# A change to a kernel

A Trainium2 kernel in raw Bass. Each change is traced through the code before it is run; then its result is given, and at the end why.

## The inputs

From the reference program:

~~~python
kernel_name = 'mk_vit_tower_d1_tok_img1024_r4_d382f7'
~~~

The reference program's inputs, by name, type and shape:

~~~text
x: float32 [16, 3, 96, 96]
L0_tok_W: float32 [256, 768]
L0_tok_b: float32 [256]
L0_attn_ln1_w: float32 [256]
L0_attn_ln1_b: float32 [256]
L0_attn_ln2_w: float32 [256]
L0_attn_ln2_b: float32 [256]
L0_attn_att_tmk: float32 [1, 1, 256]
L0_attn_att_tmv: float32 [1, 1, 256]
L0_attn_att_tmr: float32 [1, 1, 256]
L0_attn_time_decay: float32 [256]
L0_attn_time_first: float32 [256]
L0_attn_Wk: float32 [256, 256]
L0_attn_Wv: float32 [256, 256]
L0_attn_Wr: float32 [256, 256]
L0_attn_Wo: float32 [256, 256]
L0_attn_ffn_tmk: float32 [1, 1, 256]
L0_attn_ffn_tmr: float32 [1, 1, 256]
L0_attn_Wkey: float32 [1024, 256]
L0_attn_Wrec: float32 [256, 256]
L0_attn_Wval: float32 [256, 1024]
L0_ffn_w_gate: float32 [768, 256]
L0_ffn_w_up: float32 [768, 256]
L0_ffn_w_down: float32 [256, 768]
~~~

## The kernel

This version passes the check below. Parts that the changes do not touch are left out, as marked.

~~~python
import concourse.bass as bass
from concourse import mybir
from contextlib import ExitStack
P = 128
D = 256
FB = D // P
IMGS, TOK = 16, 36
NT = IMGS * TOK
PATCH = 3 * 16 * 16
PK = PATCH // P
WARM = 7
WARM_WKV = 9
WARM_MIX = 7
WARM3 = 3
WARM4, WARM5, WARM6 = 3, (6, 5, 2), 6
PIECES = 6
CH = 2
CI = IMGS // CH
CT = NT // CH
TP = TOK + 1
HK = 1024 // P
# ... lines 22 to 28 stand in the diff
ACT_SQ = (8, 7)
NQB = FF * D // P // QB
LN_EPS = 1e-5
NEG = -1e38
GAIN_TOP = 1e18
RND = 1.5 * 2.0 ** 23
WTOP = 1024.0
QMAX = 32767.0
TINY = 1e-12
VECS = ["L0_tok_b", "L0_attn_ln1_w", "L0_attn_ln1_b", "L0_attn_ln2_w", "L0_attn_ln2_b", "L0_attn_att_tmk",
        "L0_attn_att_tmv", "L0_attn_att_tmr", "L0_attn_time_decay", "L0_attn_time_first", "L0_attn_ffn_tmk",
        "L0_attn_ffn_tmr"]
def build(nc, patches_d, vecs_d, wtok_d, wk_d, wv_d, wr_d, wo_d, wrec_d, wkey_d, wval_d, wgate_d, wup_d,
          wdown_d, out_d):
    fp32, fp16 = mybir.dt.float32, mybir.dt.float16
    int16, uint16 = mybir.dt.int16, mybir.dt.uint16
    ALU = mybir.AluOpType
    ACT = mybir.ActivationFunctionType
    AX = mybir.AxisListType
    ctx = ExitStack()
    with ctx:
        def sb(name, *shape, dtype=fp32):
            return ctx.enter_context(nc.sbuf_tensor(name, list(shape), dtype))
        def sem(name):
            return ctx.enter_context(nc.semaphore(name))
        front = sb("front", P, PK * (NT + D))
        patches = front[:, 0:PK * NT].rearrange("p (c k t) -> p c k t", c=CH, k=PK)
        wtok = front[:, PK * NT:PK * (NT + D)].rearrange("p (k n) -> p k n", k=PK)
        hidden = front[:, 0:HK * NT].rearrange("p (k t) -> p k t", t=NT)
        vecs = sb("vecs", P, len(VECS), FB)
        wk, wv, wr, wo, wrec = (sb(n, P, FB, D) for n in ("wk", "wv", "wr", "wo", "wrec"))
        wkey = sb("wkey", P, FB, HK * P)
# ... lines 61 to 65 left out
        wgate, wup, wdown = (tuple(t[:, i, :].rearrange("p (k n) -> p k n", k=k) for t in (ffn_hi, ffn_lo))
                             for i, k in enumerate((FB, FB, FK)))
        tok_b, ln1_w, ln1_b, ln2_w, ln2_b, tmk, tmv, tmr, decay, first, ftmk, ftmr = (
# ... lines 69 to 84 left out
        wrow = sb("wrow", P, 3, FK)
        wrinv = sb("wrinv", P, 3, FK)
        h = sb("h", P, CH, FB, CT)
        dev = sb("dev", P, CH, FB, CT)
        sq = sb("sq", P, CH, FB, CT)
        lnr = sb("lnr", P, CH, 2, CT)
        x0 = sb("x0", P, CH, FB, CT)
        hn = sb("hn", P, CH, FB * CI, TP)
        dm, xk, xv, xr, tmp = (sb(n, P, CH, FB, CT) for n in ("dm", "xk", "xv", "xr", "tmp"))
# ... lines 94 to 104 left out
        def plain(i):
            return arena[:, i * PT:i * PT + FB * NT].rearrange("p (c b t) -> p c b t", c=CH, t=CT)
# ... lines 107 to 110 left out
        def big(i):
            return arena[:, i * FK * NT:(i + 1) * FK * NT].rearrange("p (k t) -> p k t", t=NT)
        gate, up, sig = big(0), big(1), big(2)
        def half(t, n, dtype):
            w = FK * NT // 2
            return t[:, n * w:(n + 1) * w].bitcast(dtype).rearrange("p (k t) -> p k t", t=NT)
        gate_q, sig_q = half(arena, 6, int16), half(arena, 7, uint16)
        up_q, silu_q = half(front, 0, int16), half(front, 1, int16)
        prod_q, prod_hi, prod_lo = half(arena, 6, int16), half(arena, 7, fp16), half(arena, 0, fp16)
# ... lines 120 to 122 left out
        drop = [rows(t)[:, j, :] for t in (xk, xv, xr) for j in range(2)]
        x_q = sb("x_q", P, CH, FB, CT, dtype=int16)
        x_hi = sb("x_hi", P, CH, FB, CT, dtype=fp16)
        x_lo = sb("x_lo", P, CH, FB, CT, dtype=fp16)
        wtok_mean = ffn_lo[:, 0, :].bitcast(fp32).rearrange("p (k n) -> p k n", k=PK)
        hmean = x_lo[:, :, :, :].rearrange("p c b t -> p (c b t)").bitcast(fp32).rearrange("p (c t) -> p c t", c=CH)
        mx = sb("mx", P, 5, FK)
# ... lines 130 to 137 left out
        ps = ctx.enter_context(nc.psum_tensor("ps", [P, 8, 512], fp32))
# ... lines 139 to 141 left out
        dma = {n: sem(n) for n in names}
        zeroed, const_ready, ident_ready = sem("zeroed"), sem("const_ready"), sem("ident_ready")
        wneg_ready, wseg_ready, floor_ready = sem("wneg_ready"), sem("wseg_ready"), sem("floor_ready")
        wo_sum_ready, wo_shift_ready = sem("wo_sum_ready"), sem("wo_shift_ready")
        wtok_sum_ready, wtok_ready, wtok_mean_ready = sem("wtok_sum_ready"), sem("wtok_ready"), sem("wtok_mean_ready")
        tok_mean_done, tok_mean_ready, tok_c_ready = sem("tok_mean_done"), sem("tok_mean_ready"), sem("tok_c_ready")
        hmean_done, hmean_ready = sem("hmean_done"), sem("hmean_ready")
        wo_mean_ready, wo_ready = sem("wo_mean_ready"), sem("wo_ready")
        omean_done, omean_ready, h3_ready = sem("omean_done"), sem("omean_ready"), sem("h3_ready")
        bmax_ready, bscale_ready, binv_ready = sem("bmax_ready"), sem("bscale_ready"), sem("binv_ready")
        wround_ready, wq_ready = sem("wround_ready"), sem("wq_ready")
        wrow_ready, wrinv_ready, brel_ready = sem("wrow_ready"), sem("wrinv_ready"), sem("brel_ready")
        wt_done, wt_hi_ready, wt_lo_ready = sem("wt_done"), sem("wt_hi_ready"), sem("wt_lo_ready")
        (tok_done, mean_done, var_done, k_done, v_done, r_done, o_done, rec_done, key_done, val_done) = (
            sem(n) for n in ("tok_done", "mean_done", "var_done", "k_done", "v_done", "r_done", "o_done",
                             "rec_done", "key_done", "val_done"))
        gate_done, up_done, down_done = sem("gate_done"), sem("up_done"), sem("down_done")
        h_ready, dev_ready, sq_ready, ln_ready, rstd_ready = (
            sem(n) for n in ("h_ready", "dev_ready", "sq_ready", "ln_ready", "rstd_ready"))
        h_dve_ready, dev_half_ready, sq_half_ready, fold_ready = (
            sem(n) for n in ("h_dve_ready", "dev_half_ready", "sq_half_ready", "fold_ready"))
        norm_ready, x0_ready, hn_ready, dm_ready, mix_ready = (
            sem(n) for n in ("norm_ready", "x0_ready", "hn_ready", "dm_ready", "mix_ready"))
        kp_ready, v_ready, abs_ready, ea_ready, soft_ready, logsig_ready, sig_r_ready = (
            sem(n) for n in ("kp_ready", "v_ready", "abs_ready", "ea_ready", "soft_ready", "logsig_ready",
                             "sig_r_ready"))
        pp_ready, first_ready, arg0_ready, arg1_ready, diff_ready, exp01_ready, gain_ready = (
            sem(n) for n in ("pp_ready", "first_ready", "arg0_ready", "arg1_ready", "diff_ready", "exp01_ready",
                             "gain_ready"))
        ev_ready, weight_ready, value_ready, den_ready, bonus_ready, num_ready = (
            sem(n) for n in ("ev_ready", "weight_ready", "value_ready", "den_ready", "bonus_ready", "num_ready"))
        rneg_ready, joint_ready, lnden_ready, rw_ready = (
            sem(n) for n in ("rneg_ready", "joint_ready", "lnden_ready", "rw_ready"))
        hx_ready, relu_ready, hid_ready, hid_dve_ready = (
            sem(n) for n in ("hx_ready", "relu_ready", "hid_ready", "hid_dve_ready"))
        gated_ready, h2_ready = sem("gated_ready"), sem("h2_ready")
# ... lines 178 to 196 stand in the diff
            if b is None:
                return t[:, c, :, :].rearrange("p b (i t) -> p (b i) t", t=TOK)
            return t[:, c, b, :].rearrange("p (i t) -> p i t", t=TOK)
        def now(t, c, b=None):
            return t[:, c, :, 1:TP] if b is None else t[:, c, b * CI:(b + 1) * CI, 1:TP]
        def before(t, c, b=None):
            return t[:, c, :, 0:TOK] if b is None else t[:, c, b * CI:(b + 1) * CI, 0:TOK]
        def run(t, c):
            return t[:, c, :, :].rearrange("p i t -> p (i t)")
        def bank(n, count=1):
            return ps[:, n, 0:CT] if count == 1 else ps[:, n:n + count, 0:CT]
        def twice(ap):
            return ap.unsqueeze(1).to_broadcast([P, FB, CT])
        TOKB, VAR1 = (0, 2), (6, 7)
        TOKMB, HMEANB = 5, (0, 1)
        KB, VB, RB = (0, 6), (2, 0), (4, 2)
        WTB = (0, 1, 4, 5, 0, 1, 0, 5, 4)
        OB, VAR2, RECB, KEYB, VALB = (4, 0), (7, 1), (4, 0), (2, 3), (6, 4)
        MEAN3, VAR3 = (6, 2), (7, 3)
        OMB = (7, 3)
        VAR = (VAR1, VAR2, VAR3)
        HALVED = ((0, 0), (1, 0), (2, 1))
        TILEB = (2, 3, 4, 5, 0, 1)
        MXB = 6
        GQ = {0: (gq_dve_ready, 1)}
        GQ.update({m: (gq_ready, j + 1) for j, m in enumerate(POOL_GQ)})
        block = ctx.enter_context(nc.Block())
        @block.sync
        def _(sp):
            for j in range(PIECES):
                sp.dma_start(wtok[:, j, :], wtok_d[:, j, :]).then_inc(dma["in_wtok%d" % j], 16)
# ... lines 228 to 239 left out
            for c in range(CH):
                for m in range(FB):
                    sp.wait_ge(out_ready, FB * c + m + 1)
                    sp.dma_start(out_d[:, m, c * CT:(c + 1) * CT], x0[:, c, m, :])\
# ... lines 244 to 246 left out
        def _(pool):
# ... lines 248 to 259 left out
            pool.wait_ge(floor_ready, 1)
            for c in range(CH):
                pool.wait_ge(kp_ready, c + 1)
                pool.tensor_tensor(kp[:, c, :, 0:1].rearrange("p (b i) t -> p b (i t)", b=FB),
                                   kp[:, c, :, 1:2].rearrange("p (b i) t -> p b (i t)", b=FB),
                                   floor[:, :].unsqueeze(2).to_broadcast([P, FB, CI]), ALU.add).then_inc(first_ready, 1)
            def to_int(dst, src, i, m, ready):
                pool.wait_ge(fac_ready, i + 1)
                pool.tensor_scalar(dst[:, m, :], src[:, m, :], fac[:, i:i + 1], 0.0, ALU.mult, ALU.add)\
                    .then_inc(ready, 1)
            steps = [0]
            def small(ins):
                steps[0] += 1
                ins.then_inc(part_ready, 1)
                pool.wait_ge(part_ready, steps[0])
            def col(i):
                return part[:, i:i + 1]
            def sigmoid_int(m):
                pool.wait_ge(sig_ready, m + 1)
                pool.tensor_scalar(sig_q[:, m, :], sig[:, m, :], 65536.0, 0.0, ALU.mult, ALU.add).then_inc(sigq_ready, 1)
            pool.wait_ge(fac_ready, 1)
            pool.tensor_scalar(least[:, 0:1], fac[:, 0:1], TINY, 0.0, ALU.mult, ALU.add).then_inc(least_ready, 1)
            to_int(gate_q, gate, 1, 1, gq_ready)
            sigmoid_int(0)
            to_int(gate_q, gate, 1, 2, gq_ready)
            small(pool.tensor_tensor(col(0), fac[:, 1:2], fac[:, 0:1], ALU.mult))
            pool.tensor_scalar(least[:, 1:2], col(0), TINY * 65536.0, 0.0, ALU.mult, ALU.add).then_inc(least_ready, 1)
            to_int(gate_q, gate, 1, 3, gq_ready)
            sigmoid_int(1)
            to_int(gate_q, gate, 1, 4, gq_ready)
            sigmoid_int(2)
# ... lines 291 to 307 stand in the diff
            small(pool.tensor_tensor(col(5), col(4), col(3), ALU.mult))
            small(pool.tensor_scalar(col(5), col(5), 1.0 / 65536.0, 0.0, ALU.mult, ALU.add))
            pool.wait_ge(fac_ready, 5)
            small(pool.tensor_tensor(col(6), col(5), isc[:, 4:5], ALU.mult))
            pool.tensor_scalar(out_sc[:, :], wrow[:, 2, 0:FB], col(6), 0.0, ALU.mult, ALU.add)\
                .then_inc(out_sc_ready, 1)
        @block.scalar
        def _(act):
            for j in range(PIECES):
                act.dma_start(patches[:, 0, j, :], patches_d[:, 0, j, :]).then_inc(dma["in_patch0_%d" % j], 16)
            act.dma_start(vecs[:, :, :], vecs_d).then_inc(dma["in_vecs"], 16)
            act.preload_act_table_set("natural_log_exp_and_others")
            act.wait_ge(const_ready, 3)
            for k in range(PK):
                act.wait_ge(wtok_sum_ready, k + 1)
                act.activation(wtok_mean[:, k, :], mean_w[:, :], ACT.Copy, scale=wtok_sum[:, k:k + 1])\
                    .then_inc(wtok_mean_ready, 1)
            act.wait_ge(dma["in_vecs"], 16)
            act.activation(wneg[:, :], decay, ACT.Exp).then_inc(wneg_ready, 1)
            act.wait_ge(tok_c_ready, 1)
            def embed(c, b):
                act.wait_ge(tok_done, FB * c + b + 1)
                act.activation(h[:, c, b, :], bank(TOKB[c] + b), ACT.Identity, bias=tok_c[:, b:b + 1],
                               scale=1.0 / D).then_inc(h_ready, 1)
            def square(n, c):
                if (n, c) == (0, 0):
                    for b in range(FB):
                        act.wait_ge(tok_done, b + 1)
                        act.activation(sq[:, 0, b, :], bank(TOKB[0] + b), ACT.Square, bias=tok_c[:, b:b + 1],
                                       scale=1.0 / D).then_inc((sq_half_ready, sq_ready)[b], 1)
                elif n == 0:
                    act.wait_ge(h_ready, FB)
                    act.activation(cols(sq, c), cols(h, c), ACT.Square).then_inc(sq_ready, 1)
                elif (n, c) in HALVED:
                    act.wait_ge(dev_half_ready, HALVED.index((n, c)))
# ... lines 343 to 348 left out
            def rstd(n, c):
# ... lines 350 to 352 left out
                if n == 0:
                    act.activation(lnr[:, c, 1, :], bank(VAR[n][c]), ACT.Ln, bias=eps2[:, :],
                                   scale=1.0 + LN_EPS).then_inc(ln_ready, 1)
# ... lines 356 to 359 left out
                act.activation(t, t, ACT.Exp, scale=-0.5).then_inc(rstd_ready, 1)
            def affine(n, c):
# ... lines 362 to 365 left out
                for b in range(FB):
                    act.activation(now(hn, c, b), imgs(tmp if n == 0 else xv, c, b), ACT.Identity,
                                   bias=o[:, b:b + 1], scale=w[:, b:b + 1]).then_inc(hn_ready, 1)
            def key_out(c):
                act.wait_ge(k_done, c + 1)
                act.activation(kp[:, c, :, 1:TP].rearrange("p (b i) t -> p b i t", b=FB),
                               bank(KB[c], 2).rearrange("p b (i t) -> p b i t", t=TOK), ACT.Copy).then_inc(kp_ready, 1)
            def value_out(c):
                act.wait_ge(v_done, c + 1)
                act.activation(cols(v, c), bank(VB[c], 2), ACT.Copy).then_inc(v_ready, 1)
            def centre_out():
                act.wait_ge(wo_shift_ready, 1)
                for k in range(FB):
                    act.activation(wo_mean[:, k, :], mean_w[:, :], ACT.Copy, scale=wo_sum[:, k:k + 1])\
# ... lines 380 to 386 left out
            def out_mean(c):
                act.wait_ge(omean_done, c + 1)
                act.activation(lnr[:, c, 1, :], bank(OMB[c]), ACT.Copy).then_inc(omean_ready, 1)
# ... lines 390 to 397 left out
            def soft_neg(c):
                act.wait_ge(r_done, FB * (c + 1))
                act.activation(cols(xr, c), bank(RB[c], 2), ACT.Relu, scale=-1.0).then_inc(rneg_ready, 1)
            def soft_exp(n, c):
                act.wait_ge(abs_ready, CH * n + c + 1)
                act.activation(cols(ea, c), cols(ea, c), ACT.Exp, scale=-1.0).then_inc(ea_ready, 1)
# ... lines 404 to 419 left out
            def weights_out(g0, g1):
                flat = ffn_hi[:, :, :].rearrange("p a b -> p (a b)")
                for g in range(g0, g1):
                    act.wait_ge(wt_done, g + 1)
                    act.activation(flat[:, g * 512:(g + 1) * 512], ps[:, WTB[g], :], ACT.Copy)\
                        .then_inc(wt_hi_ready, 1)
            def relu(c, m):
# ... lines 427 to 429 left out
                act.activation(hidden[:, m, c * CT:(c + 1) * CT], bank(KEYB[m % 2]), ACT.Relu)\
                    .then_inc(relu_ready, 1)
            def square_hidden(c, m):
                act.wait_ge(relu_ready, HK * c + m + 1)
                t = hidden[:, m, c * CT:(c + 1) * CT]
# ... lines 435 to 520 left out
            act.wait_ge(fac_ready, 1)
            act.activation(cols(x_q, 1), cols(dev, 1), ACT.Copy, scale=fac[:, 0:1]).then_inc(xq_act_ready, 1)
            out_mean(1)
            def evacuate(dst, i, done, ready, m):
                for c in range(CH):
                    act.wait_ge(done, CH * m + c + 1)
                    act.activation(dst[:, m, c * CT:(c + 1) * CT], bank(TILEB[(CH * m + c) % 6]), ACT.Copy,
                                   scale=wrow[:, i, m:m + 1]).then_inc(ready, 1)
            def to_int(dst, src, i, m, ready):
                act.activation(dst[:, m, :], src[:, m, :], ACT.Copy, scale=fac[:, i:i + 1]).then_inc(ready, 1)
            act.wait_ge(wrow_ready, 3 * 2)
            for m in range(FK):
                evacuate(gate, 0, gate_done, gate_ready, m)
            def gate_sigmoid(m):
                act.wait_ge(*GQ[m])
                act.activation(sig[:, m, :], gate_q[:, m, :], ACT.Sigmoid, scale=sc[:, 1:2]).then_inc(sig_ready, 1)
            def magnitude(dst, src, i, m, ready):
                act.activation(dst[:, m, :], src[:, m, :], ACT.Abs, scale=fac[:, i:i + 1]).then_inc(ready, 1)
            evacuate(up, 1, up_done, up_ready, 0)
            act.wait_ge(isc_ready, 2)
            act.activation(sc[:, 1:2], isc[:, 1:2], ACT.Copy, scale=isc[:, 0:1]).then_inc(sc_ready, 1)
            act.wait_ge(sc_ready, 1)
            gate_sigmoid(0)
            evacuate(up, 1, up_done, up_ready, 1)
            gate_sigmoid(1)
            evacuate(up, 1, up_done, up_ready, 2)
            gate_sigmoid(2)
            evacuate(up, 1, up_done, up_ready, 3)
            gate_sigmoid(3)
            evacuate(up, 1, up_done, up_ready, 4)
            evacuate(up, 1, up_done, up_ready, 5)
            gate_sigmoid(4)
# ... lines 553 to 569 stand in the diff
                dve.wait_ge(dma["in_ffn%d" % i], 16)
                w3 = ffn_raw[:, i, :].rearrange("p (n q) -> p n q", q=QB)
                dve.tensor_reduce(bmax[:, i, :], w3, AX.X, ALU.max, apply_absolute_value=True)\
                    .then_inc(bmax_ready, 1)
            def block_scales(i):
                dve.wait_ge(bmax_ready, i + 1)
                dve.tensor_scalar(bmax[:, i, :], bmax[:, i, :], 1.0 / 7.0, TINY, ALU.mult, ALU.max)\
                    .then_inc(bscale_ready, 1)
                dve.wait_ge(bscale_ready, i + 1)
                dve.reciprocal(binv[:, i, :], bmax[:, i, :]).then_inc(binv_ready, 1)
            def round_weights(i):
                w3 = ffn_raw[:, i, :].rearrange("p (n q) -> p n q", q=QB)
                q3 = ffn_int[:, :].rearrange("p (n q) -> p n q", q=QB)
                if i:
                    dve.wait_ge(wq_ready, i)
                dve.wait_ge(binv_ready, i + 1)
                dve.tensor_tensor(q3, w3, binv[:, i, :].unsqueeze(2).to_broadcast([P, NQB, QB]),
                                  ALU.mult).then_inc(wround_ready, 1)
            def row_scales(i):
                blocks = FK if i < 2 else FB
                s3 = bmax[:, i, :].rearrange("p (m n) -> p m n", m=blocks)
                dve.wait_ge(bscale_ready, i + 1)
                dve.tensor_reduce(wrow[:, i, 0:blocks], s3, AX.X, ALU.max).then_inc(wrow_ready, 1)
                dve.wait_ge(wrow_ready, 2 * i + 1)
                dve.reciprocal(wrinv[:, i, 0:blocks], wrow[:, i, 0:blocks]).then_inc(wrinv_ready, 1)
                dve.wait_ge(wrinv_ready, i + 1)
                dve.scalar_tensor_tensor(s3, s3, WTOP, wrinv[:, i, 0:blocks].unsqueeze(2)
                                         .to_broadcast([P, blocks, NQB // blocks]), ALU.mult, ALU.mult)\
                    .then_inc(brel_ready, 1)
                dve.tensor_scalar(wrow[:, i, 0:blocks], wrow[:, i, 0:blocks], 1.0 / WTOP, None, ALU.mult)\
                    .then_inc(wrow_ready, 1)
# ... lines 601 to 607 left out
            def weights_low(g0, g1):
                flat, low = (t[:, :, :].rearrange("p a b -> p (a b)") for t in (ffn_hi, ffn_lo))
                for g in range(g0, g1):
                    s = slice(g * 512, (g + 1) * 512)
                    dve.wait_ge(wt_hi_ready, g + 1)
                    dve.tensor_tensor(low[:, s], ps[:, WTB[g], :], flat[:, s], ALU.subtract)\
                        .then_inc(wt_lo_ready, 1)
            def local_max(c):
                dve.wait_ge(norm_ready, 2 * CH + c + 1)
                dve.tensor_reduce(mx[:, 0, c:c + 1], cols(dev, c), AX.XY, ALU.max, apply_absolute_value=True)\
                    .then_inc(mx_ready, 1)
# ... lines 619 to 623 left out
            def centre_weights(j):
                dve.wait_ge(dma["in_wtok%d" % j], 16)
                dve.tensor_reduce(wtok_sum[:, j:j + 1], wtok[:, j, :], AX.X, ALU.add).then_inc(wtok_sum_ready, 1)
                dve.wait_ge(wtok_sum_ready, j + 1)
                dve.tensor_scalar(wtok[:, j, :], wtok[:, j, :], float(D), wtok_sum[:, j:j + 1], ALU.mult, ALU.subtract)\
                    .then_inc(wtok_ready, 1)
            def centre_bias():
# ... lines 631 to 633 left out
                dve.tensor_scalar(tok_c[:, :], tok_b, tok_mean[:, 0:1], None, ALU.subtract).then_inc(tok_c_ready, 1)
            def deviation(c):
                dve.wait_ge(mean_done, c + 1)
                if (2, c) in HALVED:
                    dve.tensor_tensor(dev[:, c, 0, :], h[:, c, 0, :], bank(MEAN3[c]), ALU.subtract)\
                        .then_inc(dev_half_ready, 1)
                    dve.tensor_tensor(dev[:, c, 1, :], h[:, c, 1, :], bank(MEAN3[c]), ALU.subtract)\
                        .then_inc(dev_ready, 1)
                else:
                    dve.tensor_tensor(cols(dev, c), cols(h, c), twice(bank(MEAN3[c])), ALU.subtract)\
# ... lines 644 to 661 left out
            def shift(n, c):
                dve.wait_ge(hn_ready, FB * (CH * n + c + 1))
                dve.tensor_tensor(imgs(dm, c), now(hn, c), before(hn, c), ALU.subtract).then_inc(dm_ready, 1)
# ... lines 665 to 675 left out
            def exponents(c):
                dve.wait_ge(pp_ready, c + 1)
                for b in range(FB):
                    dve.scalar_tensor_tensor(now(ex[0], c, b), before(pp, c, b), wneg[:, b:b + 1],
                                             now(pp, c, b), ALU.add, ALU.subtract).then_inc(arg0_ready, 1)
                dve.tensor_tensor(now(ex[1], c), now(kp, c), now(pp, c), ALU.subtract).then_inc(arg1_ready, 1)
            def bonus_exponents(c):
                dve.wait_ge(pp_ready, c + 1)
                for b in range(FB):
                    dve.scalar_tensor_tensor(now(gain, c, b), now(kp, c, b), first[:, b:b + 1],
                                             before(pp, c, b), ALU.add, ALU.subtract).then_inc(diff_ready, 1)
# ... lines 687 to 716 left out
            def logsig(n, c):
                if n == 0:
                    dve.wait_ge(rneg_ready, c + 1)
                    dve.wait_ge(lnden_ready, c + 1)
                    dve.scalar_tensor_tensor(cols(ea, c), cols(xr, c), -1.0, cols(den, c), ALU.mult,
                                             ALU.subtract).then_inc(logsig_ready, 1)
                else:
                    dve.wait_ge(soft_ready, c + 1)
                    dve.scalar_tensor_tensor(cols(ea, c), bank(RECB[c], 2), 0.0, cols(ea, c), ALU.min,
                                             ALU.subtract).then_inc(logsig_ready, 1)
# ... lines 727 to 730 left out
            def residual(c):
                dve.wait_ge(x0_ready, c + 1)
                for b in range(FB):
                    dve.wait_ge(o_done, FB * c + b + 1)
                    last = dve.tensor_tensor(dev[:, c, b, :], x0[:, c, b, :], bank(OB[c] + b), ALU.add)
                    if b == 0 and (1, c) in HALVED:
                        last.then_inc(dev_half_ready, 1)
                last.then_inc(dev_ready, 1)
            def square_relu(c, m):
                dve.wait_ge(relu_ready, HK * c + m + 1)
                t = hidden[:, m, c * CT:(c + 1) * CT]
# ... lines 742 to 745 left out
            def out_centre():
                dve.wait_ge(dma["in_wo"], 16)
                dve.tensor_reduce(wo_sum[:, :], wo[:, :, :], AX.X, ALU.add).then_inc(wo_sum_ready, 1)
# ... lines 749 to 770 left out
            dve.tensor_scalar(floor[:, :], first, 0.0, None, ALU.min).then_inc(floor_ready, 1)
# ... lines 772 to 860 left out
            def reduce_max(i, count, ready, seen):
                dve.wait_ge(ready, seen)
                dve.tensor_reduce(mx1[:, i:i + 1], mx[:, i, 0:count], AX.X, ALU.max).then_inc(mx1_ready, 1)
            def scale(i, floor_col):
                dve.wait_ge(mxb_done, i + 1)
                if floor_col is not None:
                    dve.wait_ge(least_ready, floor_col + 1)
                dve.tensor_scalar(spill[:, :], ps[:, MXB, 0:P], 1.0 / QMAX,
                                  TINY if floor_col is None else least[:, floor_col:floor_col + 1], ALU.mult, ALU.max,
                                  accum_out=isc[:, i:i + 1]).then_inc(isc_ready, 1)
                dve.wait_ge(isc_ready, i + 1)
                dve.reciprocal(fac[:, i:i + 1], isc[:, i:i + 1]).then_inc(fac_ready, 1)
            reduce_max(0, CH, mx_ready, CH)
            weights_low(2, 3)
            scale(0, None)
            dve.wait_ge(fac_ready, 1)
            dve.tensor_scalar(cols(x_q, 0), cols(dev, 0), fac[:, 0:1], None, ALU.mult).then_inc(xq_ready, 1)
            for c in range(CH):
                dve.wait_ge((xq_ready, xq_act_ready)[c], 1)
                dve.tensor_copy(cols(x_hi, c), cols(x_q, c)).then_inc(xhi_ready, 1)
                dve.wait_ge(xhi_ready, c + 1)
                dve.wait_ge(omean_done, c + 1)
                dve.tensor_tensor(cols(x_lo, c), cols(x_q, c), cols(x_hi, c), ALU.subtract).then_inc(xlo_ready, 1)
            weights_low(3, 6)
            for m in range(FK):
                dve.wait_ge(gate_ready, CH * (m + 1))
                dve.tensor_reduce(mx[:, 1, m:m + 1], gate[:, m, :], AX.X, ALU.max, apply_absolute_value=True)\
                    .then_inc(mx_ready, 1)
                if m in (1, 3):
                    add_mean(m // 2)
            def up_max(m):
                dve.wait_ge(up_ready, CH * (m + 1))
                dve.tensor_reduce(mx[:, 2, m:m + 1], up[:, m, :], AX.X, ALU.max, apply_absolute_value=True)\
                    .then_inc(mxup_ready, 1)
            reduce_max(1, FK, mx_ready, CH + FK)
            scale(1, 0)
            dve.wait_ge(fac_ready, 2)
            dve.tensor_scalar(gate_q[:, 0, :], gate[:, 0, :], fac[:, 1:2], None, ALU.mult).then_inc(gq_dve_ready, 1)
            up_max(0)
            up_max(1)
            def silu_product(m):
                dve.wait_ge(sigq_ready, m + 1)
# ... lines 903 to 909 stand in the diff
            up_max(2)
            silu_max(0)
            silu_product(1)
# ... lines 913 to 928 stand in the diff
            scale(3, 1)
            def product_max(m):
                dve.wait_ge(uabs_ready, m + 1)
                dve.wait_ge(tabs_ready, m + 1)
# ... lines 933 to 965 stand in the diff
                for m in range(FB):
                    dve.wait_ge(down_done, FB * c + m + 1)
                    dve.scalar_tensor_tensor(x0[:, c, m, :], bank(FB * c + m), out_sc[:, m:m + 1], h[:, c, m, :],
                                             ALU.mult, ALU.add).then_inc(out_ready, 1)
        @block.tensor
        def _(pe):
            def product(dst, w, src, m, c, blocks):
                for k in range(blocks):
                    last = pe.matmul(dst, w[:, k, m * P:(m + 1) * P], src[:, c, k, :], start=(k == 0), stop=(k == blocks - 1))
                return last
            def bias_mean():
                pe.wait_ge(dma["in_vecs"], 16)
                for b in range(FB):
                    last = pe.matmul(ps[:, TOKMB, 0:1], mean_w[:, :], tok_b[:, b:b + 1], start=(b == 0),
                                     stop=(b == FB - 1))
                last.then_inc(tok_mean_done, 1)
            def embed_mean(c):
                if c == 0:
                    pe.wait_ge(wtok_mean_ready, PK)
                    pe.wait_ge(kp_ready, 1)
                for k in range(PK):
                    last = pe.matmul(bank(HMEANB[c]), wtok_mean[:, k, :], patches[:, c, k, :], start=(k == 0),
                                     stop=(k == PK - 1))
                last.then_inc(hmean_done, 1)
            def embed_first():
                for k in range(PK):
                    if k == 5:
                        bias_mean()
                    pe.wait_ge(wtok_ready, k + 1)
                    pe.wait_ge(dma["in_patch0_%d" % k], 16)
                    for m in range(FB):
                        last = pe.matmul(bank(TOKB[0] + m), wtok[:, k, m * P:(m + 1) * P], patches[:, 0, k, :],
                                         start=(k == 0), stop=(k == PK - 1))
                        if k == PK - 1:
                            last.then_inc(tok_done, 1)
            def embed(c, m, k0, k1):
                if (c, m, k0) == (1, 0, 0):
                    pe.wait_ge(dma["in_patch1"], 16)
                for k in range(k0, k1):
                    last = pe.matmul(bank(TOKB[c] + m), wtok[:, k, m * P:(m + 1) * P], patches[:, c, k, :],
                                     start=(k == 0), stop=(k == PK - 1))
                if k1 == PK:
                    last.then_inc(tok_done, 1)
            def spread(dst, src, c):
                for k in range(FB):
                    last = pe.matmul(dst, mean_w[:, :], src[:, c, k, :], start=(k == 0),
                                     stop=(k == FB - 1))
                return last
            def project(w, src, banks, done, c):
                for m in range(FB):
                    last = product(bank(banks[c] + m), w, src, m, c, FB)
                last.then_inc(done, 1)
# ... lines 1018 to 1042 left out
            def weights(g0, g1):
                for g in range(g0, g1):
# ... lines 1045 to 1051 left out
                    kb, mb = (FB, FK) if i < 2 else (FK, FB)
                    for j in range(4):
                        k, m = divmod(4 * (g % 3) + j, mb)
                        last = pe.transpose(ps[:, WTB[g], j * P:(j + 1) * P],
                                            ffn_raw[:, i, (m * kb + k) * P:(m * kb + k + 1) * P], ident[:, :])
                    last.then_inc(wt_done, 1)
# ... lines 1058 to 1078 left out
            def half_var(n, c):
                pe.wait_ge(sq_half_ready, HALVED.index((n, c)) + 1)
# ... lines 1081 to 1121 left out
            def values(c, m, k0=0, k1=HK):
# ... lines 1123 to 1127 left out
                for k in range(k0, k1):
# ... lines 1129 to 1132 left out
                    last = pe.matmul(bank(VALB[c] + m), wval[:, k, m * P:(m + 1) * P],
                                     hidden[:, k, c * CT:(c + 1) * CT], start=(k == 0), stop=(k == HK - 1))
                if k1 == HK:
                    last.then_inc(val_done, 1)
            def mean3(b):
# ... lines 1138 to 1140 left out
                last = half_mean(bank(MEAN3[1]), h, 1, b)
                if b == FB - 1:
                    last.then_inc(mean_done, 1)
# ... lines 1144 to 1196 left out
            def products(t):
                return lambda k, c: t[:, k, c * CT:(c + 1) * CT]
            def split_product(dst, w, hi, lo, ks, m, c, start, stop, lo_ready=None, count=0):
# ... lines 1200 to 1205 left out
                for k in ks:
                    last = pe.matmul(dst, w[0][:, k, ws], lo(k, c), start=False, stop=stop and k == ks[-1])
                return last
            def expand(w, done, ready, ns, before_ready=None):
                for n in ns:
# ... lines 1211 to 1213 left out
                    if 2 <= n < 6 and before_ready is None:
                        pe.wait_ge(wt_lo_ready, n + 1)
                    if n < 6 and before_ready is not None:
                        pe.wait_ge(before_ready, CH * FK - 6 + n + 1)
                    if n >= 6:
                        pe.wait_ge(ready, n - 5)
                    lo_ready = xlo_ready if m == 0 and w is wgate else None
                    if lo_ready is not None:
                        pe.wait_ge(xhi_ready, c + 1)
                    split_product(bank(TILEB[n % 6]), w, tokens(x_hi), tokens(x_lo), range(FB), m, c, True, True, lo_ready, c + 1)\
                        .then_inc(done, 1)
            pe.wait_ge(dev_ready, 2 * CH)
            pe.wait_ge(ln_ready, 4 * CH)
            out_means(0)
            out_means(1)
            warm(WARM4, 2)
            pe.wait_ge(wt_lo_ready, 3)
            expand(wgate, gate_done, gate_ready, range(CH * FK))
            expand(wup, up_done, up_ready, range(UP_EARLY), gate_ready)
            spread_maxima(1)
            expand(wup, up_done, up_ready, range(UP_EARLY, CH * FK), gate_ready)
            pe.wait_ge(up_ready, CH * FK)
            weights(6, 9)
            spread_maxima(2)
            pe.wait_ge(mxsilu_ready, 4)
            warm(WARM3, 7)
            spread_maxima(3)
            warm(WARM5[0], 7)
            pe.wait_ge(mx_ready, CH + FK + 2)
            warm(WARM5[1], 7)
            pe.wait_ge(mx_ready, CH + FK + 4)
# ... lines 1245 to 1281 stand in the diff
    from concourse.bass_utils import run_bass_kernel_spmd
    def inner(w):
        return w.reshape(-1, P, w.shape[1]).transpose(1, 0, 2)
    def outer(w):
        return w.reshape(-1, P, w.shape[1]).transpose(1, 0, 2).reshape(P, -1)
    g = {n: np.asarray(a) for n, a in inputs.items()}
    side = g["x"].shape[-1] // 16
    x = g["x"].reshape(IMGS, 3, side, 16, side, 16).transpose(1, 3, 5, 0, 2, 4)
    arrays = {
        "patches": x.reshape(PK, P, CH, CT).transpose(1, 2, 0, 3),
        "vecs": np.stack([g[n].reshape(FB, P) for n in VECS]).transpose(2, 0, 1),
        "wtok": inner(g["L0_tok_W"].T),
        "wk": inner(g["L0_attn_Wk"].T), "wv": inner(g["L0_attn_Wv"].T), "wr": inner(g["L0_attn_Wr"].T),
        "wo": inner(g["L0_attn_Wo"].T), "wrec": inner(g["L0_attn_Wrec"].T), "wkey": inner(g["L0_attn_Wkey"].T),
        "wval": inner(g["L0_attn_Wval"].T),
        "wgate": outer(g["L0_ffn_w_gate"]), "wup": outer(g["L0_ffn_w_up"]), "wdown": outer(g["L0_ffn_w_down"]),
    }
    nc = bacc.Bacc("TRN2", target_bir_lowering=False, num_devices=1)
    feeds, args = {}, []
    for name, a in arrays.items():
        feeds[name + "_dram"] = np.ascontiguousarray(a)
        args.append(nc.dram_tensor(name + "_dram", a.shape, mybir.dt.float32, kind="ExternalInput").ap())
    out = nc.dram_tensor("out_dram", (P, FB, NT), mybir.dt.float32, kind="ExternalOutput").ap()
    build(nc, *args, out)
    r = run_bass_kernel_spmd(nc, [feeds], core_ids=[0])
    y = r.results[0]["out_dram"].reshape(P, FB, IMGS, TOK)
    return np.ascontiguousarray(y.transpose(2, 3, 1, 0)).reshape(IMGS, TOK, D)
~~~

## The check

Each version is built for the chip and then run in the instruction-level simulator with its race detector on. The run must end, and the outputs must be finite and agree with the reference within bounds. A version can fail by a data race, a semaphore race, a deadlock, NaN or inf, wrong values, a read of memory that it has not written, or a refusal by the build. The simulator fills memory that was never written with NaN and refuses most reads of bytes that still belong to an earlier tile.

## Change 1, to the kernel above

~~~diff
--- before.py
+++ after.py
@@ -22,7 +22,7 @@
 FF = 768
 FK = FF // P
 EMB = 3
-POOL_GQ, POOL_UP = (1, 2, 3, 4, 5), (5, 0, 1, 2, 3, 4)
+POOL_GQ, POOL_SILU = (1, 2, 3, 4, 5), (4, 5)
 LAST = FK - 1
 UP_EARLY = 2
 QB = 32
@@ -178,19 +178,17 @@
         mx_ready, mx1_ready, mxb_done, isc_ready, fac_ready, sc_ready, least_ready, part_ready = (
             sem(n) for n in ("mx_ready", "mx1_ready", "mxb_done", "isc_ready", "fac_ready", "sc_ready",
                              "least_ready", "part_ready"))
-        uabs_ready, tabs_ready, last_ready, ohi_act_ready, olo_last_ready = (
-            sem(n) for n in ("uabs_ready", "tabs_ready", "last_ready", "ohi_act_ready", "olo_last_ready"))
+        uabs_ready, tabs_ready, ohi_act_ready, silu_pool_ready = (
+            sem(n) for n in ("uabs_ready", "tabs_ready", "ohi_act_ready", "silu_pool_ready"))
         mxup_ready, mxsilu_ready = sem("mxup_ready"), sem("mxsilu_ready")
         xq_ready, xq_act_ready, xhi_ready, xlo_ready = (
             sem(n) for n in ("xq_ready", "xq_act_ready", "xhi_ready", "xlo_ready"))
         gate_ready, up_ready = sem("gate_ready"), sem("up_ready")
         gq_ready, sig_ready, sigq_ready, silu_ready = (
             sem(n) for n in ("gq_ready", "sig_ready", "sigq_ready", "silu_ready"))
-        gq_dve_ready, uq_pool_ready, tq_pool_ready = (
-            sem(n) for n in ("gq_dve_ready", "uq_pool_ready", "tq_pool_ready"))
-        tq_ready, uq_ready, prod_ready, oq_ready, ohi_ready, olo_ready, out_sc_ready, out_ready = (
-            sem(n) for n in ("tq_ready", "uq_ready", "prod_ready", "oq_ready", "ohi_ready", "olo_ready",
-                             "out_sc_ready", "out_ready"))
+        gq_dve_ready, uq_pool_ready = sem("gq_dve_ready"), sem("uq_pool_ready")
+        tq_ready, oq_ready, ohi_ready, olo_ready, out_sc_ready, out_ready = (
+            sem(n) for n in ("tq_ready", "oq_ready", "ohi_ready", "olo_ready", "out_sc_ready", "out_ready"))
         def cols(t, c):
             return t[:, c, :, :]
         def imgs(t, c, b=None):
@@ -291,17 +289,17 @@
             to_int(gate_q, gate, 1, 5, gq_ready)
             for m in range(3, FK):
                 sigmoid_int(m)
-            pool.wait_ge(silu_ready, FK)
-            for m in POOL_UP[0:4]:
+            for m in POOL_SILU:
+                pool.wait_ge(*GQ[m])
+                pool.wait_ge(sigq_ready, m + 1)
+                pool.tensor_tensor(sig[:, m, :], sig_q[:, m, :], gate_q[:, m, :], ALU.mult).then_inc(silu_pool_ready, 1)
+            for m in range(FK):
                 to_int(up_q, up, 2, m, uq_pool_ready)
             small(pool.tensor_tensor(col(1), fac[:, 2:3], fac[:, 0:1], ALU.mult))
             small(pool.tensor_tensor(col(1), col(1), col(0), ALU.mult))
-            to_int(silu_q, sig, 3, LAST, tq_pool_ready)
+            pool.wait_ge(fac_ready, 4)
             small(pool.tensor_tensor(col(1), col(1), fac[:, 3:4], ALU.mult))
             pool.tensor_scalar(least[:, 2:3], col(1), TINY * 65536.0, 0.0, ALU.mult, ALU.add).then_inc(least_ready, 1)
-            pool.wait_ge(mx_ready, CH + FK + FK - 1)
-            for m in POOL_UP[4:]:
-                to_int(up_q, up, 2, m, uq_pool_ready)
             small(pool.tensor_tensor(col(2), isc[:, 1:2], isc[:, 0:1], ALU.mult))
             small(pool.tensor_tensor(col(3), isc[:, 2:3], isc[:, 0:1], ALU.mult))
             small(pool.tensor_tensor(col(4), isc[:, 3:4], col(2), ALU.mult))
@@ -553,17 +551,18 @@
             gate_sigmoid(5)
             weights_out(6, 9)
             act.wait_ge(fac_ready, 3)
-            for m in range(LAST):
+            for m in range(FK):
                 magnitude(up_abs, up, 2, m, uabs_ready)
             act.wait_ge(fac_ready, 4)
-            for m in range(LAST):
+            for m in range(FK):
+                if m in POOL_SILU:
+                    act.wait_ge(silu_pool_ready, POOL_SILU.index(m) + 1)
                 magnitude(silu_abs, sig, 3, m, tabs_ready)
-            for m in range(LAST):
+            for m in range(FK):
                 to_int(silu_q, sig, 3, m, tq_ready)
-            act.wait_ge(fac_ready, 5)
-            to_int(prod_q, up, 4, LAST, last_ready)
-            act.wait_ge(last_ready, 1)
-            act.activation(prod_hi[:, LAST, :], prod_q[:, LAST, :], ACT.Copy).then_inc(ohi_act_ready, 1)
+            for m in range(1, FK):
+                act.wait_ge(oq_ready, m + 1)
+                act.activation(prod_hi[:, m, :], prod_q[:, m, :], ACT.Copy).then_inc(ohi_act_ready, 1)
         @block.vector
         def _(dve):
             def block_maxima(i):
@@ -903,7 +902,10 @@
                 dve.wait_ge(*GQ[m])
                 dve.tensor_tensor(sig[:, m, :], sig_q[:, m, :], gate_q[:, m, :], ALU.mult).then_inc(silu_ready, 1)
             def silu_max(m):
-                dve.wait_ge(silu_ready, m + 1)
+                if m in POOL_SILU:
+                    dve.wait_ge(silu_pool_ready, POOL_SILU.index(m) + 1)
+                else:
+                    dve.wait_ge(silu_ready, m + 1)
                 dve.tensor_reduce(mx[:, 3, m:m + 1], sig[:, m, :], AX.X, ALU.max, apply_absolute_value=True)\
                     .then_inc(mxsilu_ready, 1)
             silu_product(0)
@@ -913,16 +915,14 @@
             up_max(3)
             silu_max(1)
             silu_product(2)
-            silu_max(2)
             up_max(4)
-            silu_product(3)
             up_max(5)
             reduce_max(2, FK, mxup_ready, FK)
+            silu_max(2)
+            scale(2, 0)
+            silu_product(3)
             silu_max(3)
-            scale(2, 0)
-            silu_product(4)
             silu_max(4)
-            silu_product(5)
             silu_max(5)
             reduce_max(3, FK, mxsilu_ready, FK)
             weights_low(6, 7)
@@ -933,33 +933,33 @@
                 dve.tensor_tensor_reduce(drop[m], silu_abs[:, m, :], up_abs[:, m, :], 1.0, 0.0, ALU.mult, ALU.max,
                                          accum_out=mx[:, 4, m:m + 1]).then_inc(mx_ready, 1)
             weights_low(7, 8)
-            product_max(0)
-            product_max(1)
-            dve.wait_ge(tq_pool_ready, 1)
-            dve.wait_ge(uq_pool_ready, 1)
-            dve.tensor_tensor(up[:, LAST, :], silu_q[:, LAST, :], up_q[:, LAST, :], ALU.mult).then_inc(prod_ready, 1)
-            dve.wait_ge(prod_ready, 1)
-            dve.tensor_reduce(mx[:, 4, LAST:FK], up[:, LAST, :], AX.X, ALU.max, apply_absolute_value=True)                .then_inc(mx_ready, 1)
-            for m in range(2, LAST):
+            for m in range(FK):
                 product_max(m)
             reduce_max(4, FK, mx_ready, CH + 2 * FK)
             weights_low(8, 9)
             scale(4, 2)
             dve.wait_ge(fac_ready, 5)
-            for m in range(LAST):
+            def scaled_product(m):
                 dve.wait_ge(tq_ready, m + 1)
-                dve.wait_ge(uq_pool_ready, POOL_UP.index(m) + 1)
+                dve.wait_ge(uq_pool_ready, m + 1)
                 dve.scalar_tensor_tensor(prod_q[:, m, :], silu_q[:, m, :], fac[:, 4:5], up_q[:, m, :], ALU.mult,
                                          ALU.mult).then_inc(oq_ready, 1)
-                dve.wait_ge(oq_ready, m + 1)
-                dve.tensor_copy(prod_hi[:, m, :], prod_q[:, m, :]).then_inc(ohi_ready, 1)
-                dve.wait_ge(ohi_ready, m + 1)
+            def product_low(m):
+                if m == 0:
+                    dve.wait_ge(ohi_ready, 1)
+                else:
+                    dve.wait_ge(ohi_act_ready, m)
                 dve.tensor_tensor(prod_lo[:, m, :], prod_q[:, m, :], prod_hi[:, m, :], ALU.subtract)\
                     .then_inc(olo_ready, 1)
-                if m == 1:
-                    dve.wait_ge(ohi_act_ready, 1)
-                    dve.tensor_tensor(prod_lo[:, LAST, :], prod_q[:, LAST, :], prod_hi[:, LAST, :], ALU.subtract)\
-                        .then_inc(olo_last_ready, 1)
+            scaled_product(0)
+            dve.wait_ge(oq_ready, 1)
+            dve.tensor_copy(prod_hi[:, 0, :], prod_q[:, 0, :]).then_inc(ohi_ready, 1)
+            product_low(0)
+            scaled_product(1)
+            for m in range(2, FK):
+                scaled_product(m)
+                product_low(m - 1)
+            product_low(LAST)
             dve.wait_ge(h3_ready, CH)
             dve.wait_ge(out_sc_ready, 1)
             for c in range(CH):
@@ -1245,37 +1245,36 @@
             warm(WARM5[2], 7)
             spread_maxima(4)
             warm(WARM6, 7)
-            def down_high(c, m, k, first=False):
-                if k == LAST:
-                    pe.wait_ge(ohi_act_ready, 1)
-                else:
-                    pe.wait_ge(ohi_ready, k + 1)
+            def down_high(c, m, k):
+                if k == 0:
+                    pe.wait_ge(ohi_ready, 1)
+                else:
+                    pe.wait_ge(ohi_act_ready, k)
                 pe.wait_ge(wt_lo_ready, 7 + 3 * k // FK)
                 for j in range(2):
                     pe.matmul(bank(FB * c + m), wdown[j][:, k, m * P:(m + 1) * P], prod_hi[:, k, c * CT:(c + 1) * CT],
-                              start=first and j == 0, stop=False)
-            def down_low(c, m, k, last=False):
+                              start=k == 0 and j == 0, stop=False)
+            def down_low(c, m, k):
+                pe.wait_ge(olo_ready, k + 1)
+                ins = pe.matmul(bank(FB * c + m), wdown[0][:, k, m * P:(m + 1) * P], prod_lo[:, k, c * CT:(c + 1) * CT],
+                                start=False, stop=k == LAST)
                 if k == LAST:
-                    pe.wait_ge(olo_last_ready, 1)
-                else:
-                    pe.wait_ge(olo_ready, k + 1)
-                ins = pe.matmul(bank(FB * c + m), wdown[0][:, k, m * P:(m + 1) * P], prod_lo[:, k, c * CT:(c + 1) * CT],
-                                start=False, stop=last)
-                if last:
                     ins.then_inc(down_done, 1)
             for k in range(LAST - 1):
                 for c in range(CH):
                     for m in range(FB):
-                        down_high(c, m, k, k == 0)
+                        down_high(c, m, k)
                 for c in range(CH):
                     for m in range(FB):
                         down_low(c, m, k)
             for c in range(CH):
                 for m in range(FB):
+                    down_high(c, m, LAST - 1)
+            for c in range(CH):
+                for m in range(FB):
+                    down_low(c, m, LAST - 1)
                     down_high(c, m, LAST)
                     down_low(c, m, LAST)
-                    down_high(c, m, LAST - 1)
-                    down_low(c, m, LAST - 1, True)
 def kernel(**inputs):
     import numpy as np
     import concourse.bacc as bacc
~~~

### Trace

1. The diff, in order.
   - Constants: `POOL_UP` goes and `POOL_SILU = (4, 5)` arrives.
   - Semaphores: `last_ready`, `olo_last_ready`, `tq_pool_ready`, `uq_ready` and `prod_ready` go; `silu_pool_ready` is added.
   - Pool: products of `sig_q` and `gate_q` into `sig` rows 4 and 5; `up_q` in rows 0..5; no `silu_q` row; waits changed.
   - Scalar: `up_abs`, `silu_abs` and `silu_q` each gain row 5; `prod_hi` rows 1..4 move here.
   - Vector: the `silu_max` wait is split; `scale(2, 0)` moves; `silu_product(4)` and `(5)` go; `product_max` covers 0..5; the final loop is pipelined.
   - Tensor: `down_high` and `down_low` take new waits, flags and order, in banks 0..3.

2. Pool products. Is everything that row 4 reads finished? The lines are `pool.wait_ge(*GQ[m])`, `pool.wait_ge(sigq_ready, m + 1)` and the multiply into `sig[:, m, :]`. GQ[4] is `(gq_ready, 4)` and GQ[5] is `(gq_ready, 5)`; Pool makes gate rows 1..5 in order, so the counts match. `sigq_ready` 5 means `sigmoid_int(4)` has both read `sig` row 4 and written `sig_q` row 4. The scalar engine's write of that row was met by `sig_ready` 5 inside `sigmoid_int`. All operands are SBUF views, so the Trainium skill's ban on GpSimd touching PSUM is not reached. The inputs are 16-bit and the output fp32, the same values as the vector form; the ordinary elementwise path on this engine computes in fp32.

3. Readers of the Pool-made rows. `silu_max(4)` waits `silu_pool_ready` 1 and `silu_max(5)` waits 2; only Pool increments it. Rows 0..3 use `silu_ready` 1..4, and `silu_product` now runs for 0, 1, 2, 3, so those counts are reached. The wait for `silu_ready` at FK left with the Pool hunk, so no printed wait asks for 6. The scalar engine reads `sig` after `fac_ready` 4, which follows `reduce_max(3, FK, mxsilu_ready, FK)`; it also waits `silu_pool_ready` for rows 4 and 5.

4. Does moving `scale(2, 0)` form a cycle? Vector order is now `up_max(5)`, `reduce_max(2)`, `silu_max(2)`, `scale(2, 0)`, `silu_product(3)`, `silu_max(3)`. The tensor engine does `spread_maxima(2)` before `pe.wait_ge(mxsilu_ready, 4)`, so `mxb_done` 3 does not depend on silu row 3. Then `silu_max(3)` brings `mxsilu_ready` to 4 and the engine goes on. Floor 0 needs `least_ready` 1, made early by Pool. Pool's `up_q` needs `fac_ready` 3, while its products precede it and need only scalar sigmoids issued before the scalar wait for `fac_ready` 3. No circle forms.

5. Pool's scalar chain. Removed waits: `silu_ready` FK, and `mx_ready` CH+FK+FK-1. The former kept nothing that the remaining `up_q` writes need: `up_q` is front words 0..1727, `up` is big(1), and `fac_ready` 3 covers all of `up` through `up_max(5)`. The latter had to do with the block that overwrote `up[:, LAST, :]`, which is gone. The `fac_ready` wait that `to_int(silu_q, ...)` carried is replaced by `pool.wait_ge(fac_ready, 4)` ahead of `fac[:, 3:4]`. That also covers `isc[:, 1:4]`. `least_ready` reaches 3 for `scale(4, 2)` without waiting on anything from that scale.

6. Added row 5 of `up_abs` and `silu_abs`. Their definitions fall in lines left out; nothing printed shows fewer than FK rows. `drop` has 3 × 2 = 6 entries, so `drop[5]` exists. `product_max(5)` waits `uabs_ready` 6 and `tabs_ready` 6, and both scalar loops now run FK times. `mx_ready` ends at 2 + 6 + 6 = 14, which is `CH + 2 * FK`; the tensor waits for 10 and 12 are met by the second and fourth products, `product_max(1)` and `product_max(3)`.

7. Aliases. `prod_q` shares half 6 with `gate_q`, `prod_hi` shares half 7 with `sig_q`, and `prod_lo` lies in `gate`. Could Pool still be reading `gate_q` row 5 when `prod_q` is written? `silu_max(5)` on the vector engine waited `silu_pool_ready` 2, well before `scale(4, 2)`. Could scalar `prod_hi` writes overtake the Pool read of `sig_q`? They follow `oq_ready` 2, which is behind that same wait. Any `silu_abs` bytes in these halves are read by products that `reduce_max(4, ..., 14)` waited for. The suspicion ends there.

8. Final vector loop. `scaled_product(0)` waits `tq_ready` 1 and `uq_pool_ready` 1; both are now in natural row order. Then `oq_ready` 1, copy, `ohi_ready` 1, low row 0. `scaled_product(1)` takes `oq_ready` to 2. For m=2: `scaled_product(2)`, then `product_low(1)` waits `ohi_act_ready` 1. Scalar row 1 waits `oq_ready` 2 and gives that 1. For m=5: `product_low(4)` waits 4; the last one waits 5, after scalar row 5 met `oq_ready` 6. `product_low(m)` for m≥1 reads `prod_q` without its own `oq_ready` wait, but the scalar copy waited for `oq_ready` m+1 and `ohi_act_ready` carries that on. The scalar engine finishes all six `silu_q` rows before these waits, so the handoff cannot lock.

9. Tensor. `down_high(k)` waits `ohi_ready` 1 for k=0 and `ohi_act_ready` k otherwise; `down_low(k)` waits `olo_ready` k+1, with the vector increments running 1..6 in row order. `start` holds only for k=0, j=0, once per bank 0..3. The Trainium skill says the first matmul of a group clears its whole bank; each group has its own bank, so none harms another. Every bank gets 6 × 3 matmuls, and the last is low row 5 with stop and `down_done`. Weight waits are 7, 7, 8, 8, 9, 9. Bank 0 also held weight group 6, read out by `weights_low(6, 7)` before `wt_lo_ready` 7. The final adds wait `down_done` per bank.

10. Leftover names. No printed line still uses a removed semaphore or `POOL_UP`; the omitted lines cannot be checked. The riskiest access is Pool's read of `sig_q` and `gate_q` rows later covered by `prod_hi` and `prod_q`; `dve.wait_ge(silu_pool_ready, POOL_SILU.index(m) + 1)` orders it. No fault was found; the remaining doubt is the unseen home of row 5 of the absolute-value buffers. The forecast is a pass.

Verdict before the run: it passes the check (chance of passing: 86 in 100).

### Result

The version was refused by the build.

~~~text
AssertionError: tensor_tensor on nc.gpsimd: mult with in0 dt.uint16, in1 dt.int16 and out dt.float32 has no Pool-engine datapath: with a floating-point out the Pool engine runs only pow, or add, subtract and mult on floating-point inputs (neuron-cc: NCC_IBIR766 "the Pool engine only supports pow/add/subtract/mult for float TensorTensor", or NCC_IXCG966 / NCC_IXCG083 when in0 is a 32- or 64-bit integer); use nc.vector.tensor_tensor
  line 1304, in kernel: build(nc, *args, out)
  line 244, in build: @block.gpsimd
  line 295, in _: pool.tensor_tensor(sig[:, m, :], sig_q[:, m, :], gate_q[:, m, :], ALU.mult).then_inc(silu_pool_ready, 1)
~~~

## Trying a fix

The message rejects Pool's `tensor_tensor`: with a floating-point out, mult needs floating-point inputs, but `sig_q` is uint16 and `gate_q` int16, while `sig` is fp32. The change moved this multiply from the vector engine to Pool for rows 4 and 5. Step 2 accepted the types, so it missed the fault. The other printed Pool `tensor_tensor` calls work on float tiles. A repair can give Pool fp32 copies of both integers, which fp32 holds exactly. `sig` row m is free after `sigq_ready` m+1, and `gate` row m after its own `gq_ready`; its maximum precedes `fac_ready` 2. The left-out `up_abs` likely shares bytes with `gate`, so as a precaution the scalar engine awaits both products before writing it. Moving the products back would undo the change.

~~~diff
--- before.py
+++ after.py
@@ -293,5 +293,7 @@
                 pool.wait_ge(*GQ[m])
                 pool.wait_ge(sigq_ready, m + 1)
-                pool.tensor_tensor(sig[:, m, :], sig_q[:, m, :], gate_q[:, m, :], ALU.mult).then_inc(silu_pool_ready, 1)
+                small(pool.tensor_copy(gate[:, m, :], gate_q[:, m, :]))
+                small(pool.tensor_copy(sig[:, m, :], sig_q[:, m, :]))
+                pool.tensor_tensor(sig[:, m, :], sig[:, m, :], gate[:, m, :], ALU.mult).then_inc(silu_pool_ready, 1)
             for m in range(FK):
                 to_int(up_q, up, 2, m, uq_pool_ready)
@@ -551,4 +553,5 @@
             gate_sigmoid(5)
             weights_out(6, 9)
+            act.wait_ge(silu_pool_ready, len(POOL_SILU))
             act.wait_ge(fac_ready, 3)
             for m in range(FK):
~~~

Both inputs of Pool's multiply are now fp32, and `small` makes each copy finish before it is read. The rounded product has the same value as before. The new scalar wait stands after all six sigmoids, on which Pool depends, so it adds no circle. Remaining risks are a refusal of the integer-to-float copy on Pool, a left-out use of `gate` rows 4 and 5, and a later fault that the build error hid. A pass is likely. Chance of passing: 80 in 100.

The patched version passed the check.

The run confirms that Pool accepts both copies and the fp32 multiply, with outputs within bounds; nothing ran on a chip. The patch cures the fault for the check and keeps both products on Pool. `up_abs` now waits for them, an overlap given up on a guess at left-out lines, untested alone; the `silu_abs` waits were redundant already, behind `fac_ready` 4. "work on float tiles" is inferred: those allocations are left out. A row of `xr`, printed as fp32, might serve as scratch instead of `gate`, if no left-out line uses it at that time; this was not tried.

## Why change 1 failed

The deciding rule comes from the message: a floating-point output limits Pool's `tensor_tensor` to pow, or to add, subtract and mult on floating-point inputs. It is enforced while `build` traces the Pool block, at the first trip of the loop, before any semaphore or schedule matters. Before the change these products ran as `dve.tensor_tensor`, which takes the same operand dtypes.

On a chip. The build refuses this version, so no program exists and nothing reaches a chip.

The trace in hindsight. Step 2 went wrong. It wrote "The inputs are 16-bit and the output fp32, the same values as the vector form; the ordinary elementwise path on this engine computes in fp32." It had the dtypes in hand, but took a remark on how Pool computes as permission for mixed integer inputs with a float output. How an engine computes does not settle which dtypes an instruction accepts. Step 5 also tied the removed `mx_ready` wait to the block that overwrote `up[:, LAST, :]`; its count of 13 stood two maxima past that block, so the printed lines do not show that purpose, and the run did not turn on it.

The printed code gave a warning. No other printed Pool `tensor_tensor` takes a tile that the printed lines show as 16-bit. In the printed lines before the patch, the 16-bit tiles otherwise reach Pool only through `tensor_scalar`, in `to_int` and `sigmoid_int`, as outputs. Nothing printed showed the new combination accepted on Pool; the exact dtype rule appears only in the message. Step 10 ranked the aliasing of `sig_q` and `gate_q` as the riskiest access and so missed the operand types of the same instruction.

To carry over. When a `tensor_tensor` moves from the vector engine to Pool, write out its operation and the dtype of both inputs and the output: by this build's message a floating-point output allows only pow, or add, subtract and mult on floating-point inputs. For a mult of a uint16 and an int16 tile with such an output, convert them first, as the patch did, or leave the product on the vector engine.
